# A change to a kernel

A Trainium2 kernel in raw Bass. Each change is traced through the code before it is run; then its result is given, and at the end why.

## The inputs

The reference program's inputs, by name, type and shape:

~~~text
x: float32 [2, 512, 128]
ctx_768: float32 [2, 32, 96]
L0_xattn_Wq: float32 [128, 128]
L0_xattn_bq: float32 [128]
L0_xattn_Wk: float32 [128, 96]
L0_xattn_bk: float32 [128]
L0_xattn_Wv: float32 [128, 96]
L0_xattn_bv: float32 [128]
L0_xattn_Wo: float32 [128, 128]
L0_xattn_bo: float32 [128]
L0_ffn_norm_scale: float32 [128]
L0_ffn_wg: float32 [128, 16]
L0_ffn_bg: float32 [16]
L0_ffn_w1: float32 [16, 128, 256]
L0_ffn_b1: float32 [16, 256]
L0_ffn_w2: float32 [16, 128, 128]
L0_ffn_b2: float32 [16, 128]
~~~

## The kernel

This version passes the check below. Parts that the changes do not touch are left out, as marked.

~~~python
import concourse.bass as bass
from concourse import mybir
from contextlib import ExitStack
FP32 = mybir.dt.float32
FP32R = mybir.dt.float32r
BF16 = mybir.dt.bfloat16
U32 = mybir.dt.uint32
ALU = mybir.AluOpType
ACT = mybir.ActivationFunctionType
AX = mybir.AxisListType
B = 2
T = 4
P = 128
N = T * P
D = 128
C = 96
KV = 32
H = 16
HD = D // H
G = 4
HG = H // G
VW = HD + 1
E = 16
I = 128
K = 4
LAG = 4
TOP = 8
SCALE = 1.0 / float(HD) ** 0.5
EPS = 1e-5
LIMIT = 7.0
ALPHA = 1.702
GELU_AT_LIMIT = LIMIT / (1.0 + 2.718281828459045 ** (-ALPHA * LIMIT))
PACK = {}
_at = 0
for _name, _n in (("wqT", D), ("woT", D), ("ident", P), ("wg", E), ("head_mask", H), ("group_mask", HG),
# ... lines 36 to 38 left out
PACK_COLS = _at
CTX = {"wkT": (0, D), "wvT": (D, 2 * D), "ctxT": (2 * D, 2 * D + B * KV)}
CTX_COLS = 2 * D + B * KV
W1 = 2 * I
Q = 4
QUADS = E // Q
def build(nc, x, pack, ctx, rows, b2, w1, w2, b1, out):
    gate_rows = nc.dram_tensor("gate_rows", (E, B, N), FP32).ap()
    st = ExitStack()
    with st:
        def sb(name, shape, dt=FP32):
            return st.enter_context(nc.sbuf_tensor(name, shape, dt))
        def sem(name):
            return st.enter_context(nc.semaphore(name))
# ... lines 53 to 59 left out
        b1p = sb("b1p", [I, E])
        def par(name):
            return pk[:, PACK[name][0]:PACK[name][1]]
        def cpar(name):
            return cx[:, CTX[name][0]:CTX[name][1]]
        ident = par("ident")
        half = sb("half", [P, T])
        ctx4 = sb("ctx4", [C + 1, B, G, KV])
        KT = sb("KT", [D, B, KV])
        KBD = sb("KBD", [D, B, H, KV])
        VBD = sb("VBD", [P, B, G, HG, VW])
        xb = sb("xb", [P, B, T, D])
# ... lines 72 to 75 left out
        xl = sb("xl", [P, B, T, D])
        xlT = sb("xlT", [D, B, N])
        qT = sb("qT", [D, B, N])
# ... lines 79 to 106 left out
        td = sb("td", [P, B, T, K])
        te = sb("te", [P, B, T, K])
# ... lines 109 to 113 left out
        gate = sb("gate", [P, B, T, E])
# ... lines 115 to 119 left out
        NS = 4
        ge = [sb(f"ge{s}", [I, N]) for s in range(NS)]
        bt = [sb(f"bt{s}", [I, N]) for s in range(NS)]
        pg = [sb(f"pg{s}", [I, N]) for s in range(NS)]
# ... lines 124 to 126 left out
        bank = [st.enter_context(nc.psum_tensor(f"bank{i}", [P, N], FP32)) for i in range(8)]
        XT, QW = bank[0], bank[1]
        SC = bank[2:6]
        PT = bank[6:8]
        XNT = [bank[2], bank[7]]
        LGP = [bank[3], bank[6]]
        GTP = [bank[6], bank[6]]
        BST = [bank[6], bank[7]]
        ACC = bank[0:2]
        HB = bank[2:4]
        HA = bank[4:6]
        pk_in = sem("pk_in")
        x_in = [sem(f"x_in{b}") for b in range(B)]
        ctx_in = sem("ctx_in")
# ... lines 141 to 143 left out
        w1_in = [sem(f"w1_in{q}") for q in range(QUADS)]
        w2_in = [sem(f"w2_in{s}") for s in range(Q)]
        gates_in = [[sem(f"gates_in{b}{s}") for s in range(Q)] for b in range(B)]
        half_set = sem("half_set"); warm_set = sem("warm_set")
        ctx4_made = sem("ctx4_made"); kv_psum = sem("kv_psum"); kt_made = sem("kt_made")
        kbd_made = sem("kbd_made"); vbd_made = sem("vbd_made"); xb_made = sem("xb_made")
        stats_made = sem("stats_made"); mv_made = sem("mv_made"); ve_made = sem("ve_made")
        rstd_made = sem("rstd_made"); xl_made = sem("xl_made"); xlT_psum = sem("xlT_psum")
        xlT_made = sem("xlT_made"); q_psum = sem("q_psum"); q_made = sem("q_made")
# ... lines 153 to 164 left out
        gate_made = sem("gate_made"); gT_psum = sem("gT_psum"); gT_made = sem("gT_made")
        gates_out = [sem(f"gates_out{b}") for b in range(B)]
        b1p_made = sem("b1p_made")
        first_w1h = sem("first_w1h"); first_w1l = sem("first_w1l")
        w1h_made = sem("w1h_made"); w1l_made = sem("w1l_made")
        hb_psum = sem("hb_psum"); ha_psum = sem("ha_psum")
        ge_made = sem("ge_made"); bt_made = sem("bt_made"); pg_made = sem("pg_made"); sg_made = sem("sg_made")
        down_done = sem("down_done"); o_made = sem("o_made")
        out_done = [sem(f"out_done{b}") for b in range(B)]
        def raw_w1(e):
            return w1_sb[:, bass.ds(e * W1, W1)]
        block = st.enter_context(nc.Block())
        @block.sync
        def _(sp):
            sp.dma_start(x_sb[:, 0], x[0].rearrange("(p t) c -> p t c", t=T)).then_inc(x_in[0], 16)
            sp.dma_start(x_sb[:, 1], x[1].rearrange("(p t) c -> p t c", t=T)).then_inc(x_in[1], 16)
            sp.dma_start(row_sb[:, 0:D], rows[0:D].partition_broadcast(P)).then_inc(rows_in, 16)
            sp.dma_start(row_sb[:, D:D + E], rows[D:D + E].partition_broadcast(P)).then_inc(rows_in, 16)
            for q in range(QUADS):
                sp.dma_start(w1_sb[:, q * Q * W1:(q + 1) * Q * W1],
                             w1[:, q * Q * W1:(q + 1) * Q * W1]).then_inc(w1_in[q], 16)
                if q == 0:
                    for s in range(Q):
                        sp.dma_start(w2s[s][:], w2[s]).then_inc(w2_in[s], 16)
                    sp.dma_start(b1_sb[:], b1).then_inc(b1_in, 16)
                    sp.dma_start(b2_sb[:], b2).then_inc(b2_in, 16)
            for b in range(B):
                sp.wait_ge(gT_made, b + 1)
                sp.dma_start(gate_rows[:, b], gT[:, b]).then_inc(gates_out[b], 16)
                sp.wait_ge(gates_out[b], 16)
                for s in range(Q):
                    sp.dma_start(gates_sb[b][s][:], gate_rows[s, b].partition_broadcast(P)
                                 ).then_inc(gates_in[b][s], 16)
            with sp.Fori(0, QUADS - 1) as q:
                for b in range(B):
                    for s in range(Q):
                        sp.wait_ge(pg_made, q * (B * Q) + (b * Q + s + 1))
                        sp.dma_start(gates_sb[b][s][:],
                                     gate_rows[bass.ds(q * Q + (Q + s), 1), b].partition_broadcast(P)
                                     ).then_inc(gates_in[b][s], 16)
                        if b == B - 1:
                            sp.wait_ge(down_done, q * (B * Q) + (b * Q + s + 1))
                            sp.dma_start(w2s[s][:], w2[bass.ds(q * Q + (Q + s), 1)].rearrange("a i d -> (a i) d")
                                         ).then_inc(w2_in[s], 16)
            for b in range(B):
                sp.wait_ge(o_made, b + 1)
                sp.dma_start(out[:, b], o_sb[:, b]).then_inc(out_done[b], 16)
            for b in range(B):
                sp.wait_ge(out_done[b], 16)
        @block.gpsimd
        def _(pool):
            nc.gpsimd.memset(half[:], -0.5).then_inc(half_set, 1)
            pool.wait_ge(half_set, 1)
            for b in range(B):
                pool.wait_ge(ve_made, b + 1)
                nc.gpsimd.tensor_tensor(rstd[:, b], ve[:, b], half[:], ALU.pow).then_inc(rstd_made, 1)
            pool.wait_ge(rows_in, 32)
            for b in range(B):
                pool.wait_ge(x_in[b], 16)
                nc.gpsimd.tensor_tensor(xb[:, b], x_sb[:, b],
                                        row_sb[:, 0:D].unsqueeze(1).to_broadcast([P, T, D]),
                                        ALU.add).then_inc(xb_made, 1)
            pool.wait_ge(pk_in, 16)
            nc.gpsimd.tensor_copy(wgh[:], par("wg")).then_inc(wgh_made, 1)
            pool.wait_ge(wgh_made, 1)
            nc.gpsimd.tensor_tensor(wgl[:], par("wg"), wgh[:].bitcast(FP32), ALU.subtract).then_inc(wgl_made, 1)
            pool.wait_ge(w1_in[0], 16)
            for s in range(Q):
                nc.gpsimd.tensor_copy(w1h[s][:], raw_w1(s)).then_inc(first_w1h, 1)
                pool.wait_ge(first_w1h, s + 1)
                nc.gpsimd.tensor_tensor(w1l[s][:], raw_w1(s), w1h[s][:].bitcast(FP32),
                                        ALU.subtract).then_inc(first_w1l, 1)
            pool.wait_ge(b1_in, 16)
            nc.gpsimd.tensor_scalar(b1p[:], b1_sb[:, E:2 * E], 1.0, None, ALU.add).then_inc(b1p_made, 1)
            for b in range(B):
                pool.wait_ge(v2b_made, b + 1)
                nc.gpsimd.tensor_tensor(r12[:, b], v2b[:, b], half[:], ALU.pow).then_inc(r12_made, 1)
                pool.wait_ge(v2a_made, b + 1)
                nc.gpsimd.tensor_tensor(r1[:, b], v2a[:, b], half[:], ALU.pow).then_inc(r1_made, 1)
                pool.wait_ge(r1_made, b + 1)
                nc.gpsimd.tensor_tensor(mr[:, b], mv2[:, b, :, 0], r1[:, b], ALU.mult).then_inc(mr_made, 1)
                nc.gpsimd.tensor_scalar(r1p[:, b], r1[:, b], 1.0, None, ALU.add).then_inc(nmr_made, 1)
                pool.wait_ge(mr_made, b + 1)
                nc.gpsimd.tensor_scalar(nmr[:, b], mr[:, b], -1.0, None, ALU.mult).then_inc(nmr_made, 1)
        @block.vector
        def _(dve):
            def moments(b):
                dve.wait_ge(x_in[b], 16)
                for t in range(T):
                    nc.vector.bn_stats(stats[:, b, t], x_sb[:, b, t]).then_inc(stats_made, 1)
                for t in range(T):
                    dve.wait_ge(stats_made, b * T + t + 1)
                    nc.vector.bn_aggr(mv[:, b, t], stats[:, b, t]).then_inc(mv_made, 1)
                dve.wait_ge(mv_made, T * (b + 1))
                nc.vector.tensor_scalar(ve[:, b], mv[:, b, :, 1], EPS, None, ALU.add).then_inc(ve_made, 1)
            def normalise(b):
                dve.wait_ge(rstd_made, b + 1)
                for t in range(T):
                    nc.vector.tensor_scalar(xl[:, b, t], x_sb[:, b, t], mv[:, b, t, 0:1], rstd[:, b, t:t + 1],
                                            ALU.subtract, ALU.mult).then_inc(xl_made, 1)
            def maximum(n):
                dve.wait_ge(scores_psum, n + 1)
                nc.vector.tensor_reduce(mx[:, n // T, n % T], SC[n % T][:].rearrange("p (h k) -> p h k", h=H),
                                        AX.X, ALU.max).then_inc(mx_made, 1)
            def less_maximum(n):
                dve.wait_ge(mx_made, n + 1)
                nc.vector.tensor_tensor(sd[:, n // T, n % T].rearrange("p (h k) -> p h k", h=H),
                                        SC[n % T][:].rearrange("p (h k) -> p h k", h=H),
                                        mx[:, n // T, n % T].unsqueeze(2).to_broadcast([P, H, KV]),
                                        ALU.subtract).then_inc(sd_made, 1)
            def one_over_sum(n):
                dve.wait_ge(pv_psum, n + 1)
                nc.vector.reciprocal(rs[:, n // T, n % T],
                                     PT[n % 2][:, 0:H * VW].rearrange("p (h d) -> p h d", h=H)[:, :, HD]
                                     ).then_inc(rs_made, 1)
            def divide(n):
                dve.wait_ge(rs_made, n + 1)
                nc.vector.tensor_tensor(on[:, n // T, n % T].rearrange("p (h d) -> p h d", h=H),
                                        PT[n % 2][:, 0:H * VW].rearrange("p (h d) -> p h d", h=H)[:, :, 0:HD],
                                        rs[:, n // T, n % T].unsqueeze(2).to_broadcast([P, H, HD]),
                                        ALU.mult).then_inc(on_made, 1)
            def residual(b):
                dve.wait_ge(wo_psum, b + 1)
                dve.wait_ge(xb_made, b + 1)
                nc.vector.tensor_tensor(x1[:, b], QW[:].rearrange("p (t c) -> p t c", t=T), xb[:, b],
                                        ALU.add).then_inc(x1_made, 1)
                dve.wait_ge(x1_made, b + 1)
                for t in range(T):
                    nc.vector.bn_stats(stats2[:, b, t], x1[:, b, t]).then_inc(stats2_made, 1)
                for t in range(T):
                    dve.wait_ge(stats2_made, b * T + t + 1)
                    nc.vector.bn_aggr(mv2[:, b, t], stats2[:, b, t]).then_inc(mv2_made, 1)
                dve.wait_ge(mv2_made, T * (b + 1))
                nc.vector.tensor_scalar(v2b[:, b], mv2[:, b, :, 1], 1.0 + EPS, EPS * EPS, ALU.mult,
                                        ALU.add).then_inc(v2b_made, 1)
                nc.vector.tensor_scalar(v2a[:, b], mv2[:, b, :, 1], EPS, None, ALU.add).then_inc(v2a_made, 1)
            def renormalise(b):
                dve.wait_ge(r12_made, b + 1)
                for t in range(T):
                    nc.vector.tensor_scalar(xn[:, b, t], x1[:, b, t], mv2[:, b, t, 0:1], r12[:, b, t:t + 1],
                                            ALU.subtract, ALU.mult).then_inc(xn_made, 1)
            def low_part(b):
                dve.wait_ge(xh_made, b + 1)
                nc.vector.scalar_tensor_tensor(xlo[:, b], XNT[b][:], par("norm_scale"), xh[:, b].bitcast(FP32),
                                               ALU.mult, ALU.subtract).then_inc(xlo_made, 1)
            def choose(b):
                dve.wait_ge(lg_psum, b + 1)
                nc.vector.tensor_tensor(lg[:, b], LGP[b][:, 0:T * E].rearrange("p (t e) -> p t e", t=T),
                                        row_sb[:, D:D + E].unsqueeze(1).to_broadcast([P, T, E]),
                                        ALU.add).then_inc(lg_made, 1)
                dve.wait_ge(lg_made, b + 1)
                for t in range(T):
                    nc.vector.max(top[:, b, t], lg[:, b, t]).then_inc(top_made, 1)
                dve.wait_ge(top_made, T * (b + 1))
                nc.vector.tensor_tensor(td[:, b], top[:, b, :, 0:K], top[:, b, :, 0:1].to_broadcast([P, T, K]),
                                        ALU.subtract).then_inc(td_made, 1)
                for t in range(T):
                    nc.vector.max_index(idx[:, b, t], top[:, b, t], lg[:, b, t]).then_inc(idx_made, 1)
                dve.wait_ge(idx_made, T * (b + 1))
                nc.vector.tensor_copy(idf[:, b], idx[:, b, :, 0:K]).then_inc(idf_made, 1)
            def weigh(b):
                dve.wait_ge(te_made, b + 1)
                nc.vector.tensor_reduce(ts[:, b], te[:, b], AX.X, ALU.add).then_inc(ts_made, 1)
                dve.wait_ge(idf_made, b + 1)
                nc.vector.tensor_tensor(oh[:, b], par("iota").unsqueeze(1).to_broadcast([P, T * K, E]),
                                        idf[:, b].rearrange("p t k -> p (t k)").unsqueeze(2)
                                        .to_broadcast([P, T * K, E]), ALU.is_equal).then_inc(oh_made, 1)
                dve.wait_ge(ts_made, b + 1)
                nc.vector.reciprocal(tr[:, b], ts[:, b]).then_inc(tr_made, 1)
                dve.wait_ge(tr_made, b + 1)
                nc.vector.tensor_tensor(gk[:, b], te[:, b], tr[:, b].unsqueeze(2).to_broadcast([P, T, K]),
                                        ALU.mult).then_inc(gk_made, 1)
                dve.wait_ge(gk_made, b + 1)
                dve.wait_ge(oh_made, b + 1)
                nc.vector.tensor_tensor(og[:, b], oh[:, b],
                                        gk[:, b].rearrange("p t k -> p (t k)").unsqueeze(2)
                                        .to_broadcast([P, T * K, E]), ALU.mult).then_inc(og_made, 1)
                dve.wait_ge(og_made, b + 1)
                nc.vector.tensor_reduce(gate[:, b], og[:, b].rearrange("p (t k) e -> p t e k", t=T),
                                        AX.X, ALU.add).then_inc(gate_made, 1)
            def upper(n, j, e):
                dve.wait_ge(hb_psum, n + 1)
                nc.vector.tensor_scalar(bt[j % NS][:], HB[j % 2][:], b1p[:, bass.ds(e, 1)], LIMIT + 1.0,
                                        ALU.add, ALU.min).then_inc(bt_made, 1)
            def gated(n, j, q):
                dve.wait_ge(bt_made, n + 1)
                dve.wait_ge(gates_in[j // Q][j % Q], q * 16 + 16)
                nc.vector.scalar_tensor_tensor(pg[j % NS][:], bt[j % NS][:], 1.0 - LIMIT, gates_sb[j // Q][j % Q][:],
                                               ALU.max, ALU.mult).then_inc(pg_made, 1)
            def product(n, j):
                dve.wait_ge(ge_made, n + 1)
                dve.wait_ge(pg_made, n + 1)
                nc.vector.scalar_tensor_tensor(sg[j % NS][:], ge[j % NS][:], GELU_AT_LIMIT, pg[j % NS][:],
                                               ALU.min, ALU.mult).then_inc(sg_made, 1)
            nc.vector.memset(warm[:], 0.0).then_inc(warm_set, 1)
            moments(0)
            dve.wait_ge(ctx_in, 16)
            nc.vector.tensor_copy(ctx4[:], cpar("ctxT").rearrange("c (b k) -> c b k", b=B).unsqueeze(2)
                                  .to_broadcast([C + 1, B, G, KV])).then_inc(ctx4_made, 1)
            normalise(0)
            moments(1)
            dve.wait_ge(kv_psum, 1)
            nc.vector.tensor_copy(KT[:], PT[0][:, 0:B * KV].rearrange("p (b k) -> p b k", b=B)).then_inc(kt_made, 1)
            dve.wait_ge(kt_made, 1)
            dve.wait_ge(pk_in, 16)
            for b in range(B):
                nc.vector.tensor_tensor(KBD[:, b], KT[:, b].unsqueeze(1).to_broadcast([D, H, KV]),
                                        par("head_mask").unsqueeze(2).to_broadcast([D, H, KV]),
                                        ALU.mult).then_inc(kbd_made, 1)
            normalise(1)
            dve.wait_ge(kv_psum, 2)
            for b in range(B):
                for g in range(G):
                    nc.vector.tensor_tensor(
                        VBD[:, b, g, :, 0:HD],
                        PT[1][:, b * D + g * 32:b * D + g * 32 + 32].rearrange("p (j d) -> p j d", d=HD),
                        par("group_mask").unsqueeze(2).to_broadcast([P, HG, HD]), ALU.mult).then_inc(vbd_made, 1)
                nc.vector.tensor_copy(VBD[:, b, :, :, HD], par("group_mask").unsqueeze(1)
                                      .to_broadcast([P, G, HG])).then_inc(vbd_made, 1)
            for n in range(B * T + LAG):
                if n >= LAG:
                    one_over_sum(n - LAG)
# ... lines 387 to 389 left out
                    divide(n - LAG)
                if n < B * T:
                    maximum(n)
                if n == T + LAG + 1:
                    residual(0)
            dve.wait_ge(rows_in, 32)
            renormalise(0)
            residual(1)
            low_part(0)
            choose(0)
            renormalise(1)
            weigh(0)
            dve.wait_ge(b1p_made, 1)
            low_part(1)
            upper(0, 0, 0)
            upper(1, 1, 1)
            choose(1)
            gated(0, 0, 0)
            gated(1, 1, 0)
            product(0, 0)
            weigh(1)
            for j in (2, 3):
                upper(j, j, j)
                product(j - 1, j - 1)
                gated(j, j, 0)
            def step(q, k):
                n, j = q * (B * Q) + (Q + k), (Q + k) % (B * Q)
                later = k // Q
                upper(n, j, q * Q + (Q * later + j % Q))
                product(n - 1, (j - 1) % (B * Q))
                gated(n, j, q + later)
# ... lines 421 to 436 left out
        def _(act):
            act.dma_start(cx[:], ctx).then_inc(ctx_in, 16)
            act.dma_start(pk[:], pack).then_inc(pk_in, 16)
            nc.scalar.preload_act_table(ACT.Exp)
            def query(b):
                act.wait_ge(xlT_psum, b + 1)
                nc.scalar.copy(xlT[:, b], XT[:]).then_inc(xlT_made, 1)
                act.wait_ge(q_psum, b + 1)
                nc.scalar.activation(qT[:, b], QW[:], ACT.Identity, bias=par("bq")).then_inc(q_made, 1)
            def exponential(n):
                act.wait_ge(sd_made, n + 1)
                nc.scalar.activation(pr[:, n // T, n % T], sd[:, n // T, n % T], ACT.Exp,
                                     scale=SCALE).then_inc(pr_made, 1)
            def out_of_psum(n):
                act.wait_ge(pT_psum, n + 1)
                nc.scalar.copy(pT[:, n // T, n % T], PT[n % 2][:]).then_inc(pT_made, 1)
            def output(b):
                act.wait_ge(oT_psum, b + 1)
                nc.scalar.copy(oT[:, b], XT[:]).then_inc(oT_made, 1)
            def bases(b):
                act.wait_ge(nmr_made, 2 * (b + 1))
                for t in range(T):
                    nc.scalar.activation(base[:, b, t], x1[:, b, t], ACT.Identity, bias=nmr[:, b, t:t + 1],
                                         scale=r1p[:, b, t:t + 1]).then_inc(base_made, 1)
            def high_part(b):
                act.wait_ge(xnT_psum, b + 1)
                nc.scalar.activation(xh[:, b], XNT[b][:], ACT.Copy, scale=par("norm_scale")).then_inc(xh_made, 1)
            def base_out(b):
                act.wait_ge(baseT_psum, B - b)
                nc.scalar.copy(baseT[:, b], BST[b][:]).then_inc(baseT_made, 1)
            def choice(b):
                act.wait_ge(td_made, b + 1)
                nc.scalar.activation(te[:, b], td[:, b], ACT.Exp).then_inc(te_made, 1)
            def gates(b):
                act.wait_ge(gT_psum, b + 1)
                nc.scalar.copy(gT[:, b], GTP[b][0:E, :]).then_inc(gT_made, 1)
            def activate(n, j, e):
                act.wait_ge(ha_psum, n + 1)
                nc.scalar.activation(ge[j % NS][:], HA[j % 2][:], ACT.Gelu_apprx_sigmoid,
                                     bias=b1_sb[:, bass.ds(e, 1)]).then_inc(ge_made, 1)
            act.wait_ge(pk_in, 16)
            query(0)
            query(1)
            for n in range(B * T + 1):
                if n < B * T:
                    exponential(n)
                if n:
                    out_of_psum(n - 1)
                if n == B * T - 1:
                    output(0)
            output(1)
            high_part(0)
            choice(0)
            bases(0)
            high_part(1)
            gates(0)
            act.wait_ge(b1_in, 16)
            activate(0, 0, 0)
            activate(1, 1, 1)
            choice(1)
            bases(1)
            activate(2, 2, 2)
            gates(1)
            activate(3, 3, 3)
            base_out(1)
            base_out(0)
            def step(q, k):
                n, j = q * (B * Q) + (Q + k), (Q + k) % (B * Q)
                activate(n, j, q * Q + (Q * (k // Q) + j % Q))
            for q in range(1, QUADS):
                act.wait_ge(w1_in[q], 16)
            with act.Fori(0, QUADS - 1) as q:
                for k in range(B * Q):
                    step(q, k)
                    if k < Q:
                        nc.scalar.copy(w1h[k][:], raw_w1(q * Q + (Q + k))).then_inc(w1h_made, 1)
            for k in range(Q):
                step(QUADS - 1, k)
        @block.tensor
        def _(pe):
            def warm_up(count):
                for _ in range(count):
                    nc.tensor.matmul(SC[0][:], warm[:, 0:P], warm[:], start=True, stop=True)
            def project(b):
                for t in range(T):
                    pe.wait_ge(xl_made, b * T + t + 1)
                    if b and t == 0:
                        pe.wait_ge(xlT_made, b)
                    last = nc.tensor.transpose(XT[:, t * P:(t + 1) * P], xl[:, b, t], ident)
                last.then_inc(xlT_psum, 1)
            def queries(b):
                pe.wait_ge(xlT_made, b + 1)
                if b:
                    pe.wait_ge(q_made, b)
                nc.tensor.matmul(QW[:], par("wqT"), xlT[:, b], start=True, stop=True).then_inc(q_psum, 1)
            def scores(n):
                b, t = n // T, n % T
                if t == 0:
                    pe.wait_ge(q_made, b + 1)
                    pe.wait_ge(kbd_made, b + 1)
                if b:
                    pe.wait_ge(sd_made, n - T + 1)
                nc.tensor.matmul(SC[t][:], qT[:, b, t * P:(t + 1) * P], KBD[:, b].rearrange("p h k -> p (h k)"),
                                 start=True, stop=True).then_inc(scores_psum, 1)
            def transpose_probs(n):
                pe.wait_ge(pr_made, n + 1)
                if n >= 2:
                    pe.wait_ge(on_made, n - 1)
                for g in range(G):
                    last = nc.tensor.transpose(PT[n % 2][:, g * P:(g + 1) * P],
                                               pr[:, n // T, n % T, g * P:(g + 1) * P], ident)
                last.then_inc(pT_psum, 1)
            def values(n):
                pe.wait_ge(pT_made, n + 1)
                for g in range(G):
                    last = nc.tensor.matmul(PT[n % 2][:, g * HG * VW:(g + 1) * HG * VW],
                                            pT[:, n // T, n % T, g * P:(g + 1) * P],
                                            VBD[:, n // T, g].rearrange("p j d -> p (j d)"), start=True, stop=True)
                last.then_inc(pv_psum, 1)
            def transpose_output(b):
                for t in range(T):
                    pe.wait_ge(on_made, b * T + t + 1)
                    last = nc.tensor.transpose(XT[:, t * P:(t + 1) * P], on[:, b, t], ident)
                last.then_inc(oT_psum, 1)
            def combine(b):
                pe.wait_ge(oT_made, b + 1)
                if b:
                    pe.wait_ge(x1_made, b)
                for t in range(T):
                    last = nc.tensor.matmul(QW[:, t * P:(t + 1) * P], oT[:, b, t * P:(t + 1) * P], par("woT"),
                                            start=True, stop=True)
                last.then_inc(wo_psum, 1)
            def transpose_xn(b):
                for t in range(T):
                    pe.wait_ge(xn_made, b * T + t + 1)
                    last = nc.tensor.transpose(XNT[b][:, t * P:(t + 1) * P], xn[:, b, t], ident)
                last.then_inc(xnT_psum, 1)
            def transpose_base(b):
                pe.wait_ge(base_made, T * (b + 1))
                if b == 0:
                    pe.wait_ge(gT_made, 2)
                for t in range(T):
                    last = nc.tensor.transpose(BST[b][:, t * P:(t + 1) * P], base[:, b, t], ident)
                last.then_inc(baseT_psum, 1)
            def logits(b):
                pe.wait_ge(xh_made, b + 1)
                pe.wait_ge(xlo_made, b + 1)
                pe.wait_ge(wgl_made, 1)
                if b:
                    pe.wait_ge(gT_made, 1)
                for t in range(T):
                    o, c = LGP[b][:, t * E:(t + 1) * E], slice(t * P, (t + 1) * P)
                    nc.tensor.matmul(o, xh[:, b, c], wgh[:], start=True, stop=False)
                    nc.tensor.matmul(o, xlo[:, b, c], wgh[:], start=False, stop=False)
                    last = nc.tensor.matmul(o, xh[:, b, c], wgl[:], start=False, stop=True)
                last.then_inc(lg_psum, 1)
            def transpose_gates(b):
                pe.wait_ge(gate_made, b + 1)
                if b:
                    pe.wait_ge(lg_made, 2)
                for t in range(T):
                    last = nc.tensor.transpose(GTP[b][0:E, t * P:(t + 1) * P], gate[:, b, t], ident)
                last.then_inc(gT_psum, 1)
            def bias_term(b):
                pe.wait_ge(gT_made, b + 1)
                pe.wait_ge(b2_in, 16)
                pe.wait_ge(x1_made, 2)
                nc.tensor.matmul(ACC[b][:], b2_sb[:], gT[:, b], start=True, stop=False, skip_group_check=True)
            def up(n, j):
                s, b = j % Q, j // Q
                if isinstance(n, int) and n < Q:
                    pe.wait_ge(first_w1l, n + 1)
                    pe.wait_ge(lg_made, 1)
                for cols, dst, done, read in ((slice(I, 2 * I), HB[j % 2], hb_psum, bt_made),
                                              (slice(0, I), HA[j % 2], ha_psum, ge_made)):
                    if not isinstance(n, int) or n >= 2:
                        pe.wait_ge(read, n - 1)
                    nc.tensor.matmul(dst[:], w1h[s][:, cols], xh[:, b], start=True, stop=False)
                    nc.tensor.matmul(dst[:], w1h[s][:, cols], xlo[:, b], start=False, stop=False)
                    nc.tensor.matmul(dst[:], w1l[s][:, cols], xh[:, b], start=False, stop=True).then_inc(done, 1)
            def down(n, j, q, last=False):
                s, b = j % Q, j // Q
                pe.wait_ge(sg_made, n + 1)
                if b == 0:
                    pe.wait_ge(w2_in[s], q * 16 + 16)
                nc.tensor.matmul(ACC[b][:], w2s[s][:], sg[j % NS][:], start=False, stop=last,
                                 skip_group_check=True).then_inc(down_done, 1)
            pe.wait_ge(warm_set, 1)
            warm_up(5)
            pe.wait_ge(ctx_in, 16)
            pe.wait_ge(ctx4_made, 1)
            nc.tensor.matmul(PT[0][:, 0:B * KV], cpar("wkT"), cpar("ctxT"), start=True, stop=True).then_inc(kv_psum, 1)
            for b in range(B):
                last = nc.tensor.matmul(PT[1][:, b * D:(b + 1) * D], ctx4[:, b].rearrange("c g k -> c (g k)"),
                                        cpar("wvT"), start=True, stop=True)
            last.then_inc(kv_psum, 1)
            pe.wait_ge(pk_in, 16)
            project(0)
            queries(0)
            project(1)
            pe.wait_ge(vbd_made, (G + 1) * B)
            for n in range(B * T + 3):
                if n == 2:
                    queries(1)
                if n < B * T:
                    scores(n)
                if n >= 3:
                    values(n - 3)
                if 2 <= n < B * T + 2:
                    transpose_probs(n - 2)
                if n == T + LAG:
                    transpose_output(0)
                if n == T + LAG + 1:
                    combine(0)
            transpose_output(1)
            transpose_xn(0)
            combine(1)
            logits(0)
            up(0, 0)
            transpose_xn(1)
            transpose_gates(0)
            up(1, 1)
            logits(1)
            bias_term(0)
            down(0, 0, 0)
            up(2, 2)
            transpose_gates(1)
            down(1, 1, 0)
            up(3, 3)
            transpose_base(1)
            bias_term(1)
            transpose_base(0)
            def step(q, k):
                n, j = q * (B * Q) + (Q + k), (Q + k) % (B * Q)
                if k >= Q:
                    pe.wait_ge(w1l_made, q * Q + (k - Q + 1))
                up(n, j)
                down(n - 2, (j - 2) % (B * Q), q + (1 if k - 2 >= Q else 0))
# ... lines 675 to 681 left out
def kernel(x, ctx_768, L0_xattn_Wq, L0_xattn_bq, L0_xattn_Wk, L0_xattn_bk, L0_xattn_Wv, L0_xattn_bv,
# ... lines 683 to 690 left out
    x, ctx, wq, bq, wk, bk, wv, bv, wo, bo, ns, wg, bg, w1, b1, w2, b2 = a
    f = np.float32
    p = np.arange(P)
    ident = np.eye(P, dtype=f)
    head_mask = (p[:, None] // HD == np.arange(H)[None]).astype(f)
    group_mask = (p[:, None] // KV == np.arange(HG)[None]).astype(f)
# ... lines 697 to 709 left out
    args = [nc.dram_tensor(f"in_{k}", v.shape, mybir.dt.from_np(v.dtype), kind="ExternalInput").ap()
            for k, v in arrays.items()]
    out = nc.dram_tensor("out", (D, B, N), FP32, kind="ExternalOutput").ap()
# ... lines 713 to 717 left out
~~~

## The check

Each version is built for the chip and then run in the instruction-level simulator with its race detector on. The run must end, and the outputs must be finite and agree with the reference within bounds. A version can fail by a data race, a semaphore race, a deadlock, NaN or inf, wrong values, a read of memory that it has not written, or a refusal by the build. The simulator fills memory that was never written with NaN and refuses most reads of bytes that still belong to an earlier tile.

## Change 1, to the kernel above

~~~diff
--- before.py
+++ after.py
@@ -23,13 +23,15 @@
 E = 16
 I = 128
 K = 4
+WARM = (9, 1)
 LAG = 4
 TOP = 8
 SCALE = 1.0 / float(HD) ** 0.5
 EPS = 1e-5
+EULER = 2.718281828459045
 LIMIT = 7.0
 ALPHA = 1.702
-GELU_AT_LIMIT = LIMIT / (1.0 + 2.718281828459045 ** (-ALPHA * LIMIT))
+GELU_AT_LIMIT = LIMIT / (1.0 + EULER ** (-ALPHA * LIMIT))
 PACK = {}
 _at = 0
 for _name, _n in (("wqT", D), ("woT", D), ("ident", P), ("wg", E), ("head_mask", H), ("group_mask", HG),
@@ -64,6 +66,7 @@
             return cx[:, CTX[name][0]:CTX[name][1]]
         ident = par("ident")
         half = sb("half", [P, T])
+        euler = sb("euler", [P, T, K])
         ctx4 = sb("ctx4", [C + 1, B, G, KV])
         KT = sb("KT", [D, B, KV])
         KBD = sb("KBD", [D, B, H, KV])
@@ -129,10 +132,13 @@
         SC = bank[2:6]
         PT = bank[6:8]
         XNT = [bank[2], bank[7]]
-        LGP = [bank[3], bank[6]]
-        GTP = [bank[6], bank[6]]
+        LGP = [bank[3], bank[7]]
+        GTP = [bank[0], bank[1]]
         BST = [bank[6], bank[7]]
+        GB = [bank[6], bank[1]]
         ACC = bank[0:2]
+        QUERY_STEPS = ((0, slice(0, N // 2), bank[0], bank[1]), (0, slice(N // 2, N), bank[4], bank[5]),
+                       (1, slice(0, N), bank[0], bank[1]))
         HB = bank[2:4]
         HA = bank[4:6]
         pk_in = sem("pk_in")
@@ -144,7 +150,7 @@
         w1_in = [sem(f"w1_in{q}") for q in range(QUADS)]
         w2_in = [sem(f"w2_in{s}") for s in range(Q)]
         gates_in = [[sem(f"gates_in{b}{s}") for s in range(Q)] for b in range(B)]
-        half_set = sem("half_set"); warm_set = sem("warm_set")
+        half_set = sem("half_set"); euler_set = sem("euler_set"); te1_made = sem("te1_made"); warm_set = sem("warm_set")
         ctx4_made = sem("ctx4_made"); kv_psum = sem("kv_psum"); kt_made = sem("kt_made")
         kbd_made = sem("kbd_made"); vbd_made = sem("vbd_made"); xb_made = sem("xb_made")
         stats_made = sem("stats_made"); mv_made = sem("mv_made"); ve_made = sem("ve_made")
@@ -165,6 +171,7 @@
         gate_made = sem("gate_made"); gT_psum = sem("gT_psum"); gT_made = sem("gT_made")
         gates_out = [sem(f"gates_out{b}") for b in range(B)]
         b1p_made = sem("b1p_made")
+        gb_psum = sem("gb_psum")
         first_w1h = sem("first_w1h"); first_w1l = sem("first_w1l")
         w1h_made = sem("w1h_made"); w1l_made = sem("w1l_made")
         hb_psum = sem("hb_psum"); ha_psum = sem("ha_psum")
@@ -192,7 +199,7 @@
                 sp.wait_ge(gT_made, b + 1)
                 sp.dma_start(gate_rows[:, b], gT[:, b]).then_inc(gates_out[b], 16)
                 sp.wait_ge(gates_out[b], 16)
-                for s in range(Q):
+                for s in range(0 if b else 2, Q):
                     sp.dma_start(gates_sb[b][s][:], gate_rows[s, b].partition_broadcast(P)
                                  ).then_inc(gates_in[b][s], 16)
             with sp.Fori(0, QUADS - 1) as q:
@@ -214,6 +221,10 @@
         @block.gpsimd
         def _(pool):
             nc.gpsimd.memset(half[:], -0.5).then_inc(half_set, 1)
+            nc.gpsimd.memset(euler[:], EULER).then_inc(euler_set, 1)
+            pool.wait_ge(ctx_in, 16)
+            nc.gpsimd.tensor_copy(ctx4[:], cpar("ctxT").rearrange("c (b k) -> c b k", b=B).unsqueeze(2)
+                                  .to_broadcast([C + 1, B, G, KV])).then_inc(ctx4_made, 1)
             pool.wait_ge(half_set, 1)
             for b in range(B):
                 pool.wait_ge(ve_made, b + 1)
@@ -246,6 +257,9 @@
                 nc.gpsimd.tensor_scalar(r1p[:, b], r1[:, b], 1.0, None, ALU.add).then_inc(nmr_made, 1)
                 pool.wait_ge(mr_made, b + 1)
                 nc.gpsimd.tensor_scalar(nmr[:, b], mr[:, b], -1.0, None, ALU.mult).then_inc(nmr_made, 1)
+            pool.wait_ge(euler_set, 1)
+            pool.wait_ge(td_made, 2)
+            nc.gpsimd.tensor_tensor(te[:, 1], euler[:], td[:, 1], ALU.pow).then_inc(te1_made, 1)
         @block.vector
         def _(dve):
             def moments(b):
@@ -262,6 +276,22 @@
                 for t in range(T):
                     nc.vector.tensor_scalar(xl[:, b, t], x_sb[:, b, t], mv[:, b, t, 0:1], rstd[:, b, t:t + 1],
                                             ALU.subtract, ALU.mult).then_inc(xl_made, 1)
+            def keys(b):
+                dve.wait_ge(kv_psum, 1)
+                dve.wait_ge(pk_in, 16)
+                nc.vector.tensor_tensor(KBD[:, b], PT[0][:, b * KV:(b + 1) * KV].unsqueeze(1)
+                                        .to_broadcast([D, H, KV]),
+                                        par("head_mask").unsqueeze(2).to_broadcast([D, H, KV]),
+                                        ALU.mult).then_inc(kbd_made, 1)
+            def value_blocks():
+                dve.wait_ge(kv_psum, 2)
+                nc.vector.tensor_tensor(VBD[:, :, :, :, 0:HD].rearrange("p b g j d -> p (b g) j d"),
+                                        PT[1][:, 0:B * D].rearrange("p (a j d) -> p a j d", j=HG, d=HD),
+                                        par("group_mask").unsqueeze(1).unsqueeze(3)
+                                        .to_broadcast([P, B * G, HG, HD]), ALU.mult).then_inc(vbd_made, 1)
+                nc.vector.tensor_copy(VBD[:, :, :, :, HD].rearrange("p b g j -> p (b g) j"),
+                                      par("group_mask").unsqueeze(1).to_broadcast([P, B * G, HG])
+                                      ).then_inc(vbd_made, 1)
             def maximum(n):
                 dve.wait_ge(scores_psum, n + 1)
                 nc.vector.tensor_reduce(mx[:, n // T, n % T], SC[n % T][:].rearrange("p (h k) -> p h k", h=H),
@@ -323,7 +353,7 @@
                 dve.wait_ge(idx_made, T * (b + 1))
                 nc.vector.tensor_copy(idf[:, b], idx[:, b, :, 0:K]).then_inc(idf_made, 1)
             def weigh(b):
-                dve.wait_ge(te_made, b + 1)
+                dve.wait_ge((te_made, te1_made)[b], 1)
                 nc.vector.tensor_reduce(ts[:, b], te[:, b], AX.X, ALU.add).then_inc(ts_made, 1)
                 dve.wait_ge(idf_made, b + 1)
                 nc.vector.tensor_tensor(oh[:, b], par("iota").unsqueeze(1).to_broadcast([P, T * K, E]),
@@ -348,8 +378,13 @@
                                         ALU.add, ALU.min).then_inc(bt_made, 1)
             def gated(n, j, q):
                 dve.wait_ge(bt_made, n + 1)
-                dve.wait_ge(gates_in[j // Q][j % Q], q * 16 + 16)
+                dve.wait_ge(gates_in[j // Q][j % Q], q * 16 + (0 if j < 2 else 16))
                 nc.vector.scalar_tensor_tensor(pg[j % NS][:], bt[j % NS][:], 1.0 - LIMIT, gates_sb[j // Q][j % Q][:],
+                                               ALU.max, ALU.mult).then_inc(pg_made, 1)
+            def first_gated(n):
+                dve.wait_ge(bt_made, n + 1)
+                dve.wait_ge(gb_psum, n + 1)
+                nc.vector.scalar_tensor_tensor(pg[n][:], bt[n][:], 1.0 - LIMIT, GB[n][:],
                                                ALU.max, ALU.mult).then_inc(pg_made, 1)
             def product(n, j):
                 dve.wait_ge(ge_made, n + 1)
@@ -358,29 +393,9 @@
                                                ALU.min, ALU.mult).then_inc(sg_made, 1)
             nc.vector.memset(warm[:], 0.0).then_inc(warm_set, 1)
             moments(0)
-            dve.wait_ge(ctx_in, 16)
-            nc.vector.tensor_copy(ctx4[:], cpar("ctxT").rearrange("c (b k) -> c b k", b=B).unsqueeze(2)
-                                  .to_broadcast([C + 1, B, G, KV])).then_inc(ctx4_made, 1)
             normalise(0)
+            keys(0)
             moments(1)
-            dve.wait_ge(kv_psum, 1)
-            nc.vector.tensor_copy(KT[:], PT[0][:, 0:B * KV].rearrange("p (b k) -> p b k", b=B)).then_inc(kt_made, 1)
-            dve.wait_ge(kt_made, 1)
-            dve.wait_ge(pk_in, 16)
-            for b in range(B):
-                nc.vector.tensor_tensor(KBD[:, b], KT[:, b].unsqueeze(1).to_broadcast([D, H, KV]),
-                                        par("head_mask").unsqueeze(2).to_broadcast([D, H, KV]),
-                                        ALU.mult).then_inc(kbd_made, 1)
-            normalise(1)
-            dve.wait_ge(kv_psum, 2)
-            for b in range(B):
-                for g in range(G):
-                    nc.vector.tensor_tensor(
-                        VBD[:, b, g, :, 0:HD],
-                        PT[1][:, b * D + g * 32:b * D + g * 32 + 32].rearrange("p (j d) -> p j d", d=HD),
-                        par("group_mask").unsqueeze(2).to_broadcast([P, HG, HD]), ALU.mult).then_inc(vbd_made, 1)
-                nc.vector.tensor_copy(VBD[:, b, :, :, HD], par("group_mask").unsqueeze(1)
-                                      .to_broadcast([P, G, HG])).then_inc(vbd_made, 1)
             for n in range(B * T + LAG):
                 if n >= LAG:
                     one_over_sum(n - LAG)
@@ -390,28 +405,37 @@
                     divide(n - LAG)
                 if n < B * T:
                     maximum(n)
+                if n == 0:
+                    keys(1)
+                if n == 1:
+                    normalise(1)
+                if n == 2:
+                    value_blocks()
                 if n == T + LAG + 1:
                     residual(0)
+                if n == T + LAG + 2:
+                    renormalise(0)
+            low_part(0)
+            residual(1)
             dve.wait_ge(rows_in, 32)
-            renormalise(0)
-            residual(1)
-            low_part(0)
             choose(0)
             renormalise(1)
             weigh(0)
             dve.wait_ge(b1p_made, 1)
+            upper(0, 0, 0)
             low_part(1)
-            upper(0, 0, 0)
             upper(1, 1, 1)
+            first_gated(0)
+            first_gated(1)
+            product(0, 0)
             choose(1)
-            gated(0, 0, 0)
-            gated(1, 1, 0)
-            product(0, 0)
+            upper(2, 2, 2)
+            product(1, 1)
             weigh(1)
-            for j in (2, 3):
-                upper(j, j, j)
-                product(j - 1, j - 1)
-                gated(j, j, 0)
+            upper(3, 3, 3)
+            gated(2, 2, 0)
+            product(2, 2)
+            gated(3, 3, 0)
             def step(q, k):
                 n, j = q * (B * Q) + (Q + k), (Q + k) % (B * Q)
                 later = k // Q
@@ -438,11 +462,14 @@
             act.dma_start(cx[:], ctx).then_inc(ctx_in, 16)
             act.dma_start(pk[:], pack).then_inc(pk_in, 16)
             nc.scalar.preload_act_table(ACT.Exp)
-            def query(b):
-                act.wait_ge(xlT_psum, b + 1)
-                nc.scalar.copy(xlT[:, b], XT[:]).then_inc(xlT_made, 1)
-                act.wait_ge(q_psum, b + 1)
-                nc.scalar.activation(qT[:, b], QW[:], ACT.Identity, bias=par("bq")).then_inc(q_made, 1)
+            def project_out(i):
+                b, cols, xt, _ = QUERY_STEPS[i]
+                act.wait_ge(xlT_psum, i + 1)
+                nc.scalar.copy(xlT[:, b, cols], xt[:, cols]).then_inc(xlT_made, 1)
+            def query(i):
+                b, cols, _, qw = QUERY_STEPS[i]
+                act.wait_ge(q_psum, i + 1)
+                nc.scalar.activation(qT[:, b, cols], qw[:, cols], ACT.Identity, bias=par("bq")).then_inc(q_made, 1)
             def exponential(n):
                 act.wait_ge(sd_made, n + 1)
                 nc.scalar.activation(pr[:, n // T, n % T], sd[:, n // T, n % T], ACT.Exp,
@@ -475,6 +502,8 @@
                 nc.scalar.activation(ge[j % NS][:], HA[j % 2][:], ACT.Gelu_apprx_sigmoid,
                                      bias=b1_sb[:, bass.ds(e, 1)]).then_inc(ge_made, 1)
             act.wait_ge(pk_in, 16)
+            project_out(0)
+            project_out(1)
             query(0)
             query(1)
             for n in range(B * T + 1):
@@ -482,21 +511,25 @@
                     exponential(n)
                 if n:
                     out_of_psum(n - 1)
-                if n == B * T - 1:
+                if n == 1:
+                    project_out(2)
+                if n == 2:
+                    query(2)
+                if n == B * T - 2:
                     output(0)
             output(1)
             high_part(0)
             choice(0)
-            bases(0)
+            nc.scalar.preload_act_table(ACT.Gelu_apprx_sigmoid)
             high_part(1)
-            gates(0)
             act.wait_ge(b1_in, 16)
             activate(0, 0, 0)
             activate(1, 1, 1)
-            choice(1)
-            bases(1)
+            gates(0)
+            bases(0)
             activate(2, 2, 2)
             gates(1)
+            bases(1)
             activate(3, 3, 3)
             base_out(1)
             base_out(0)
@@ -517,23 +550,26 @@
             def warm_up(count):
                 for _ in range(count):
                     nc.tensor.matmul(SC[0][:], warm[:, 0:P], warm[:], start=True, stop=True)
-            def project(b):
-                for t in range(T):
+            def project(i):
+                b, cols, xt, _ = QUERY_STEPS[i]
+                if b:
+                    pe.wait_ge(xlT_made, 1)
+                for t in range(cols.start // P, cols.stop // P):
                     pe.wait_ge(xl_made, b * T + t + 1)
-                    if b and t == 0:
-                        pe.wait_ge(xlT_made, b)
-                    last = nc.tensor.transpose(XT[:, t * P:(t + 1) * P], xl[:, b, t], ident)
+                    last = nc.tensor.transpose(xt[:, t * P:(t + 1) * P], xl[:, b, t], ident)
                 last.then_inc(xlT_psum, 1)
-            def queries(b):
-                pe.wait_ge(xlT_made, b + 1)
+            def queries(i):
+                b, cols, _, qw = QUERY_STEPS[i]
+                pe.wait_ge(xlT_made, i + 1)
                 if b:
-                    pe.wait_ge(q_made, b)
-                nc.tensor.matmul(QW[:], par("wqT"), xlT[:, b], start=True, stop=True).then_inc(q_psum, 1)
+                    pe.wait_ge(q_made, 1)
+                nc.tensor.matmul(qw[:, cols], par("wqT"), xlT[:, b, cols], start=True, stop=True).then_inc(q_psum, 1)
             def scores(n):
                 b, t = n // T, n % T
                 if t == 0:
-                    pe.wait_ge(q_made, b + 1)
                     pe.wait_ge(kbd_made, b + 1)
+                if n in (0, T // 2, T):
+                    pe.wait_ge(q_made, 1 + n // (T // 2))
                 if b:
                     pe.wait_ge(sd_made, n - T + 1)
                 nc.tensor.matmul(SC[t][:], qT[:, b, t * P:(t + 1) * P], KBD[:, b].rearrange("p h k -> p (h k)"),
@@ -542,12 +578,18 @@
                 pe.wait_ge(pr_made, n + 1)
                 if n >= 2:
                     pe.wait_ge(on_made, n - 1)
+                elif n == 0:
+                    pe.wait_ge(kbd_made, B)
+                else:
+                    pe.wait_ge(vbd_made, 2)
                 for g in range(G):
                     last = nc.tensor.transpose(PT[n % 2][:, g * P:(g + 1) * P],
                                                pr[:, n // T, n % T, g * P:(g + 1) * P], ident)
                 last.then_inc(pT_psum, 1)
             def values(n):
                 pe.wait_ge(pT_made, n + 1)
+                if n == 0:
+                    pe.wait_ge(vbd_made, 2)
                 for g in range(G):
                     last = nc.tensor.matmul(PT[n % 2][:, g * HG * VW:(g + 1) * HG * VW],
                                             pT[:, n // T, n % T, g * P:(g + 1) * P],
@@ -573,8 +615,10 @@
                 last.then_inc(xnT_psum, 1)
             def transpose_base(b):
                 pe.wait_ge(base_made, T * (b + 1))
-                if b == 0:
-                    pe.wait_ge(gT_made, 2)
+                if b:
+                    pe.wait_ge(lg_made, 2)
+                else:
+                    pe.wait_ge(pg_made, 1)
                 for t in range(T):
                     last = nc.tensor.transpose(BST[b][:, t * P:(t + 1) * P], base[:, b, t], ident)
                 last.then_inc(baseT_psum, 1)
@@ -582,8 +626,6 @@
                 pe.wait_ge(xh_made, b + 1)
                 pe.wait_ge(xlo_made, b + 1)
                 pe.wait_ge(wgl_made, 1)
-                if b:
-                    pe.wait_ge(gT_made, 1)
                 for t in range(T):
                     o, c = LGP[b][:, t * E:(t + 1) * E], slice(t * P, (t + 1) * P)
                     nc.tensor.matmul(o, xh[:, b, c], wgh[:], start=True, stop=False)
@@ -593,10 +635,18 @@
             def transpose_gates(b):
                 pe.wait_ge(gate_made, b + 1)
                 if b:
-                    pe.wait_ge(lg_made, 2)
+                    pe.wait_ge(pg_made, 2)
                 for t in range(T):
                     last = nc.tensor.transpose(GTP[b][0:E, t * P:(t + 1) * P], gate[:, b, t], ident)
                 last.then_inc(gT_psum, 1)
+            def spread_gates(n):
+                if n == 1:
+                    pe.wait_ge(x1_made, 2)
+                for t in range(T):
+                    last = nc.tensor.matmul(GB[n][:, t * P:(t + 1) * P],
+                                            gate[:, 0, t, n:n + 1].to_broadcast([P, P]), ident,
+                                            start=True, stop=True)
+                last.then_inc(gb_psum, 1)
             def bias_term(b):
                 pe.wait_ge(gT_made, b + 1)
                 pe.wait_ge(b2_in, 16)
@@ -606,6 +656,7 @@
                 s, b = j % Q, j // Q
                 if isinstance(n, int) and n < Q:
                     pe.wait_ge(first_w1l, n + 1)
+                if isinstance(n, int) and n == 1:
                     pe.wait_ge(lg_made, 1)
                 for cols, dst, done, read in ((slice(I, 2 * I), HB[j % 2], hb_psum, bt_made),
                                               (slice(0, I), HA[j % 2], ha_psum, ge_made)):
@@ -622,47 +673,52 @@
                 nc.tensor.matmul(ACC[b][:], w2s[s][:], sg[j % NS][:], start=False, stop=last,
                                  skip_group_check=True).then_inc(down_done, 1)
             pe.wait_ge(warm_set, 1)
-            warm_up(5)
+            warm_up(WARM[0])
             pe.wait_ge(ctx_in, 16)
+            nc.tensor.matmul(PT[0][:, 0:B * KV], cpar("wkT"), cpar("ctxT"), start=True, stop=True).then_inc(kv_psum, 1)
             pe.wait_ge(ctx4_made, 1)
-            nc.tensor.matmul(PT[0][:, 0:B * KV], cpar("wkT"), cpar("ctxT"), start=True, stop=True).then_inc(kv_psum, 1)
             for b in range(B):
                 last = nc.tensor.matmul(PT[1][:, b * D:(b + 1) * D], ctx4[:, b].rearrange("c g k -> c (g k)"),
                                         cpar("wvT"), start=True, stop=True)
             last.then_inc(kv_psum, 1)
             pe.wait_ge(pk_in, 16)
+            warm_up(WARM[1])
             project(0)
+            project(1)
             queries(0)
-            project(1)
-            pe.wait_ge(vbd_made, (G + 1) * B)
+            queries(1)
             for n in range(B * T + 3):
                 if n == 2:
-                    queries(1)
+                    project(2)
+                if n == 3:
+                    queries(2)
                 if n < B * T:
                     scores(n)
                 if n >= 3:
                     values(n - 3)
                 if 2 <= n < B * T + 2:
                     transpose_probs(n - 2)
-                if n == T + LAG:
+                if n == B * T - 1:
                     transpose_output(0)
-                if n == T + LAG + 1:
+                if n == B * T:
                     combine(0)
+            transpose_xn(0)
             transpose_output(1)
-            transpose_xn(0)
+            logits(0)
             combine(1)
-            logits(0)
             up(0, 0)
+            up(1, 1)
             transpose_xn(1)
+            spread_gates(0)
             transpose_gates(0)
-            up(1, 1)
+            spread_gates(1)
+            up(2, 2)
             logits(1)
             bias_term(0)
             down(0, 0, 0)
-            up(2, 2)
+            up(3, 3)
             transpose_gates(1)
             down(1, 1, 0)
-            up(3, 3)
             transpose_base(1)
             bias_term(1)
             transpose_base(0)
~~~

### Trace

1. Inventory, in the diff's order.
   - Constants `WARM`, `EULER`; new SBUF `euler` [P,T,K].
   - PSUM map: `LGP[1]` bank 7, `GTP` banks 0 and 1, new `GB` banks 6 and 1, and `QUERY_STEPS` using banks 0/1, 4/5, 0/1.
   - New semaphores `euler_set`, `te1_made`, `gb_psum`.
   - SP: the first fills of `gates_sb[0][0]` and `gates_sb[0][1]` are dropped.
   - Pool: `ctx4` copy, `euler` memset, `te[:, 1]` by pow.
   - DVE: `keys`, `value_blocks`, `first_gated`, a changed `gated` count, new order.
   - ACT: `project_out`/`query` split into three steps, `output(0)` at n=6, tail reordered.
   - PE: `project`/`queries` in three steps, changed waits in `scores`, `transpose_probs`, `values`, `transpose_base`, `logits`, `transpose_gates` and `up`, new `spread_gates`, new order.

2. Context and keys. Pool waits `ctx_in` 16 before copying `ctx4`, and PE waits `ctx4_made` 1 before the value matmuls. The key matmul needs only `ctx_in`. `keys(b)` reads bank 6 after `kv_psum` 1 and `pk_in`. Bank 6 is next written by `transpose_probs(0)`, which waits `kbd_made` 2. Its neighbour writes bank 7, a different bank. Closed.

3. Value blocks. The output free dims are 8, 4, 8. The input is 256 columns as (8,4,8), and b*128+g*32+j*8+d matches the removed slices. The mask has steps 0,1,0. Each operand has three free dims, and the Trainium skill describes this vector form as three 3-D patterns, with partitions counted apart. Increments fall from 10 to 2. `values(0)` and `transpose_probs(1)` wait `vbd_made` 2, so bank 7 is read before it is overwritten.

4. Query split. Step 0 is columns 0:256 through banks 0/1, and step 1 is columns 256:512 through 4/5. `scores(0)` waits `q_made` 1 and `scores(2)` waits 2. That second wait also covers ACT's reads of banks 4 and 5 before SC[2] and SC[3] land there. `project(2)` waits `xlT_made` 1 (bank 0 read) and `xl_made` up to 8. `queries(2)` waits `xlT_made` 3 and `q_made` 1. `scores(4)` waits `q_made` 3.
   Could this deadlock? PE n=2 `project(2)` needs DVE n=1 `normalise(1)`, which needs only `scores_psum` 2 from PE n=1. ACT n=1 `out_of_psum(0)` needs PE n=2 `transpose_probs(0)`, and `project_out(2)` follows it. PE n=3 can then run. No cycle shows; lines 387 to 389 are left out.

5. Attention tail. PE n=7 `transpose_output(0)` waits `on_made` 4, from DVE n=7 with `pv_psum` 4 out of PE n=6. ACT n=6 copies it, PE n=8 `combine(0)` takes `oT_made` 1, and DVE n=9 `residual(0)` follows. `renormalise(0)` at n=10 needs Pool's `r12`, which has no later dependency. `transpose_output(1)` writes bank 0 after `oT_made` 1 was waited on. `combine(1)` writes bank 1 after `x1_made` 1. Closed.

6. `up(0, 0)` without `lg_made`. It writes banks 2 and 4. Bank 2's readers `high_part(0)` and `low_part(0)` are covered by the `xh_made` and `xlo_made` waits in `logits(0)`, which precedes it. `up(1, 1)` writes bank 3, read by `choose(0)`, and waits `lg_made` 1. Closed.

7. New bank users. `transpose_gates(0)` writes bank 0 after `combine(1)` waited `oT_made` 2, and `bias_term(0)` waits `gT_made` 1. `spread_gates(1)` writes bank 1 after `x1_made` 2. `transpose_gates(1)` waits `pg_made` 2, so bank 1 was read. `logits(1)` writes bank 7 after `xh_made` 2 and `xlo_made` 2. `transpose_base(1)` waits `lg_made` 2; `transpose_base(0)` waits `pg_made` 1 for bank 6. PSUM reuse is ordered.

8. Gate counts. `gates_in[0][0]` now receives its first 16 inside SP's loop at q=0. DVE step k=4, q=0 has j=0, later=1, so it waits 1*16+0=16. For j=2 it waits 32: one initial fill plus one loop fill. The counts agree.

9. Pow on Pool. `te[:, 1]` = e to `td`, with `td` at or below zero. It waits `euler_set` 1 and `td_made` 2, and `weigh(1)` waits `te1_made` 1. `te[:, 0]` still comes from ACT. Closed.

10. Spread arithmetic. With the stationary operand `gate[:, 0, t, n:n + 1].to_broadcast([P, P])` and `ident` moving, out[m, c] = gate[c, t, n], which is the wanted row for batch 0, experts 0 and 1. `first_gated` has one PSUM tensor input and waits `gb_psum` n+1.

11. Who orders the read of `gate[:, 0]`? Its writer is `weigh(0)`: `nc.vector.tensor_reduce(gate[:, b], ...).then_inc(gate_made, 1)`. The body of `spread_gates(n)` has one wait, `if n == 1: pe.wait_ge(x1_made, 2)`. For n=0 it has none.
    The PE order is `up(1, 1)`, `transpose_xn(1)`, `spread_gates(0)`, `transpose_gates(0)`, `spread_gates(1)`. The only `pe.wait_ge(gate_made, b + 1)` is in `transpose_gates`, one call later.

12. Does an earlier PE wait imply it? `up(1, 1)` waits `first_w1l` 2 and `lg_made` 1, the latter at the start of `choose(0)`. `transpose_xn(1)` waits `xn_made` 5 to 8, from `renormalise(1)`. DVE order is `choose(0)`, `renormalise(1)`, `weigh(0)`, so `xn_made` 8 is reached before `weigh(0)` starts. `weigh(0)` then has a chain of reductions, a reciprocal and multiplications ending in `gate`. PE needs only four transposes before `spread_gates(0)`, so its matmuls very likely read `gate[:, 0, :, 0]` before the write. No semaphore path joins the two. The Trainium skill says engines run independently and unsynchronised access to the same memory is a hazard. `spread_gates(1)` is covered because `transpose_gates(0)` has waited on the same queue.

13. Rest of the tail for deadlock. `logits(1)` needs `low_part(1)`, which needs `high_part(1)`, after `choice(0)` on ACT; none needs a later PE item. `up(2, 2)` needs `bt_made` 1 and `ge_made` 1. `up(3, 3)` needs 2 and 2. `transpose_gates(1)` needs `weigh(1)`. `down(1, 1, 0)` needs `product(1, 1)`. No cycle shows.

14. Weighing. The one fault found is certain on every schedule as a missing order: PE's four matmuls of `spread_gates(0)` against DVE's reduction into `gate[:, 0]`. Its likely consequence is also a read of NaN fill in `gate`, which could be reported as an unwritten read or as NaN in bank 6. The primary nature is an unordered read and write of one SBUF tile, and the race detector is on. The forecast is a data race, with an unwritten read or NaN as the alternative reports.

Verdict before the run: it fails with a data race (chance of passing: 4 in 100).

### Result

The version read memory that it had not written, or went out of bounds.

~~~text
RuntimeError: Attempt to read data for sbuf tensor gate (id: 63) accessed memory that's uninitialized
~~~

## Trying a fix

Steps 11 and 12 found this fault: the message names `gate`, which the four matmuls of `spread_gates(0)` read before `weigh(0)` has written it. A repair can supply a `gate_made` wait of 1 ahead of those matmuls, inside `spread_gates`, where it belongs to the read.

~~~diff
--- before.py
+++ after.py
@@ -641,4 +641,5 @@
                 last.then_inc(gT_psum, 1)
             def spread_gates(n):
+                pe.wait_ge(gate_made, 1)
                 if n == 1:
                     pe.wait_ge(x1_made, 2)
~~~

`gate_made` reaches 1 only when the reduction of `weigh(0)` has completed, so the read follows the write. The second increment comes from `weigh(1)`, later on DVE than `first_gated(0)`, which needs `gb_psum` 1, so the count stays safe. No cycle arises: `weigh(0)` needs only `te_made` 1 and `choose(0)`, all fed by PE work before `spread_gates(0)`. What remains is a fault hidden later in the tail or in left-out lines, which seems unlikely. Chance of passing: 90 in 100.

The patched version passed the check.

The run confirms that the added wait cures the refusal; the patched version was not run on a chip. PE gives up only running ahead into `weigh(0)`: `transpose_gates(0)` waits for the same count next. For `spread_gates(1)` the wait is already met. The forecast's "needs only `te_made` 1 and `choose(0)`" is false: `renormalise(1)` precedes `weigh(0)` on DVE and waits `r12_made` 2. That count needs `combine(1)`, which is also earlier on PE, so no cycle arises. Nor did the wait have to stand inside `spread_gates`: a call of `transpose_gates(0)` before `spread_gates(0)` would put its own wait for `gate_made` 1 ahead of the matmuls.

## Why change 1 failed

The deciding rule is in the check: a version can fail by a read of memory that it has not written, and here the matmul's read of `gate` was refused as one. Before the change PE's printed reads of `gate` were the transposes in `transpose_gates`, which stand behind `pe.wait_ge(gate_made, b + 1)`.

On a chip this would do harm too (not run): by the Trainium skill's architecture overview, engines synchronise only through semaphores, so PE could load stale bytes as gates.

The trace in hindsight. Steps 11 and 12 found the right pair. Step 14 went wrong in its ranking: "The primary nature is an unordered read and write of one SBUF tile, and the race detector is on." It assumed that the missing order would be reported before the content of the bytes, without asking whether `gate[:, 0]` had any earlier writer.

The printed code shows none. Step 12 had already placed PE's read well ahead of that first write, so the read meets bytes never written, which the check names as a failure of its own. Step 14 mentioned that outcome but ranked it second. Its other alternative, NaN in bank 6, did not come first either: the read was refused.

Step 4 has a smaller slip, which did not decide the run. Its "which needs only `scores_psum` 2 from PE n=1" leaves out that `normalise(1)` itself waits `rstd_made` 2. Pool supplies that count after `moments(1)`, which is earlier on DVE, so it adds no cycle.

To carry over. When a change adds an earlier reader of a buffer on another engine, look for a wait on that engine, placed before the new read and not in the next call, that orders the read after the producer, directly or through a chain of other waits. If the unguarded read is a matmul's, as here, reaches bytes with no previous writer and comes well before their first write, forecast an unwritten read ahead of a race.
